# Keeping the split FFN gate and up weights in DRAM so the second pass over token blocks reloads them

A Trainium2 kernel in raw Bass, reviewed for correctness before it was run.

## The reference

~~~python
import numpy as np
import jax
import jax.numpy as jnp
def _softmax(x, axis=-1):
    return jax.nn.softmax(x, axis=axis)
def _gelu(x):
    return jax.nn.gelu(x, approximate=True)
def _silu(x):
    return jax.nn.silu(x)
def _sigmoid(x):
    return jax.nn.sigmoid(x)
def _layernorm(x, axis=-1, eps=1e-05):
    m = jnp.mean(x, axis=axis, keepdims=True)
    v = jnp.var(x, axis=axis, keepdims=True)
    return (x - m) / jnp.sqrt(v + eps)
def _scatter_add(tgt, idx, src, axis=0):
    return tgt.at[idx].add(src)
def _segment_sum(src, seg, n):
    return jax.ops.segment_sum(src, seg, n)
kernel_name = 'mk_seq_postln_d1_jaxref_r4_c45933'
def setup_inputs(seed: int=0):
    np.random.seed(seed)
    _w = jnp.asarray
    def _L0_attn_setup():
        import jax, jax.numpy as jnp
        import numpy as np
        K_FACTOR = 0.5
        key = jax.random.key(seed)
        k1, k2, k3, k4 = jax.random.split(key, 4)
        B, S, H, I = (1, 512, 1024, 2752)
        x = jax.random.normal(k1, (B, S, H), dtype=jnp.float32)
        w_gate = jax.random.normal(k2, (I, H), dtype=jnp.float32) * 0.02
        w_up = jax.random.normal(k3, (I, H), dtype=jnp.float32) * 0.02
        w_down = jax.random.normal(k4, (H, I), dtype=jnp.float32) * 0.02
        return {'x': x, 'w_gate': w_gate, 'w_up': w_up, 'w_down': w_down}
    _L0_attn_in = _L0_attn_setup()
    def _L0_ffn_setup():
        import jax, jax.numpy as jnp
        import numpy as np
        LORA_SCALING = 1.0 / 2.0
        def _qlora_linear(x, wq, A, B):
            w = jnp.tile(wq, (1, 4))
            base = x @ w.T
            lora = x @ A.T @ B.T
            return base + lora * LORA_SCALING
        key = jax.random.key(seed)
        ks = jax.random.split(key, 10)
        d, h, r = (1024, 2752, 2)
        return {'x': jax.random.normal(ks[0], (16, 1, d), dtype=jnp.float32), 'w1q': jax.random.normal(ks[1], (h, d // 4), dtype=jnp.float32) * 0.02, 'a1': jax.random.normal(ks[2], (r, d), dtype=jnp.float32) * 0.02, 'b1': jax.random.normal(ks[3], (h, r), dtype=jnp.float32) * 0.02, 'w3q': jax.random.normal(ks[4], (h, d // 4), dtype=jnp.float32) * 0.02, 'a3': jax.random.normal(ks[5], (r, d), dtype=jnp.float32) * 0.02, 'b3': jax.random.normal(ks[6], (h, r), dtype=jnp.float32) * 0.02, 'w2q': jax.random.normal(ks[7], (d, h // 4), dtype=jnp.float32) * 0.02, 'a2': jax.random.normal(ks[8], (r, h), dtype=jnp.float32) * 0.02, 'b2': jax.random.normal(ks[9], (d, r), dtype=jnp.float32) * 0.02}
    _L0_ffn_in = _L0_ffn_setup()
    _d = {'L0_attn_x': _L0_attn_in['x'], 'L0_attn_w_gate': _L0_attn_in['w_gate'], 'L0_attn_w_up': _L0_attn_in['w_up'], 'L0_attn_w_down': _L0_attn_in['w_down'], 'L0_ffn_w1q': _L0_ffn_in['w1q'], 'L0_ffn_a1': _L0_ffn_in['a1'], 'L0_ffn_b1': _L0_ffn_in['b1'], 'L0_ffn_w3q': _L0_ffn_in['w3q'], 'L0_ffn_a3': _L0_ffn_in['a3'], 'L0_ffn_b3': _L0_ffn_in['b3'], 'L0_ffn_w2q': _L0_ffn_in['w2q'], 'L0_ffn_a2': _L0_ffn_in['a2'], 'L0_ffn_b2': _L0_ffn_in['b2']}
    _x0 = _d['L0_attn_x']
    _d['L0_attn_x'] = jax.random.normal(jax.random.fold_in(jax.random.key(seed), 1), (2, 1024, 1024), dtype=_x0.dtype)
    del _x0
    return _d
def reference(L0_attn_x, L0_attn_w_gate, L0_attn_w_up, L0_attn_w_down, L0_ffn_w1q, L0_ffn_a1, L0_ffn_b1, L0_ffn_w3q, L0_ffn_a3, L0_ffn_b3, L0_ffn_w2q, L0_ffn_a2, L0_ffn_b2):
    def _L0_attn_ref(x, w_gate, w_up, w_down):
        import jax, jax.numpy as jnp
        import numpy as np
        K_FACTOR = 0.5
        s = jax.nn.silu(jnp.einsum('bsh,ih->bsi', x, w_gate))
        B, S, I = s.shape
        k = int(K_FACTOR * I)
        _, idx = jax.lax.top_k(-jnp.abs(s), k)
        flat = s.reshape(B * S, I)
        rows = jnp.arange(B * S)[:, None]
        flat = flat.at[rows, idx.reshape(B * S, k)].set(0.0)
        s = flat.reshape(B, S, I)
        s = s * jnp.einsum('bsh,ih->bsi', x, w_up)
        return jnp.einsum('bsi,hi->bsh', s, w_down)
    def _L0_ffn_ref(x, w1q, a1, b1, w3q, a3, b3, w2q, a2, b2):
        import jax, jax.numpy as jnp
        import numpy as np
        LORA_SCALING = 1.0 / 2.0
        def _qlora_linear(x, wq, A, B):
            w = jnp.tile(wq, (1, 4))
            base = x @ w.T
            lora = x @ A.T @ B.T
            return base + lora * LORA_SCALING
        gate = jax.nn.silu(_qlora_linear(x, w1q, a1, b1))
        up = _qlora_linear(x, w3q, a3, b3)
        return _qlora_linear(gate * up, w2q, a2, b2)
    x = L0_attn_x
    x = _layernorm(x + _L0_attn_ref(x, L0_attn_w_gate, L0_attn_w_up, L0_attn_w_down), axis=-1)
    x = _layernorm(x + _L0_ffn_ref(x, L0_ffn_w1q, L0_ffn_a1, L0_ffn_b1, L0_ffn_w3q, L0_ffn_a3, L0_ffn_b3, L0_ffn_w2q, L0_ffn_a2, L0_ffn_b2), axis=-1)
    return x
_drawn_inputs = setup_inputs
def setup_inputs(seed=0):
    import zlib
    import numpy as np
    out = dict(_drawn_inputs(seed))
    spreads = {}
    factors = {'L0_ffn_a1': 8.0,
     'L0_ffn_b1': 8.0,
     'L0_ffn_a3': 8.0,
     'L0_ffn_b3': 8.0,
     'L0_ffn_a2': 8.0,
     'L0_ffn_b2': 8.0}
    for name, (base, spread) in spreads.items():
        noise = np.random.default_rng([zlib.crc32(name.encode()), seed]).standard_normal(out[name].shape)
        drawn = base * np.exp(spread * noise) if base else spread * noise
        out[name] = jnp.asarray(drawn.astype(out[name].dtype))
    for name, factor in factors.items():
        out[name] = (out[name] * factor).astype(out[name].dtype)
    return out
~~~

## The kernel before

This version passed the check below.

Parts that the change does not touch are left out, as marked.

~~~python
from contextlib import ExitStack
import concourse.bass as bass
from concourse import mybir
F32 = mybir.dt.float32
F32R = mybir.dt.float32r
I8 = mybir.dt.int8
I32 = mybir.dt.int32
ALU = mybir.AluOpType
ACT = mybir.ActivationFunctionType
AX = mybir.AxisListType
P = 128
TOK, H, I = 2048, 1024, 2752
TB = 512
NB = TOK // TB
NT = TB // P
KH = H // P
CW = 512
WIDTHS = (CW, CW, CW, CW, 384, 320)
NJ = len(WIDTHS)
FIRST = [sum(WIDTHS[:j]) for j in range(NJ)]
assert sum(WIDTHS) == I
EW = 344
KEEP_FROM = I // 2
NC = -(-I // P)
TAIL = I - (NC - 1) * P
SQ = 32
GROUPS = P // SQ
RING = 5
SETS = [list(range(FIRST[j] // P, -(-(FIRST[j] + WIDTHS[j]) // P))) for j in range(NJ)]
ROUNDS = 6
BIG = 1.0e30
EPS = 1e-5
NG = NJ * KH
ND = 2 * NC
Y_ROWS = NT * H // TB
YC = NC - Y_ROWS
J_Y = next(j for j in range(NJ) if SETS[j][-1] >= YC)
J_ORDER = list(range(J_Y, NJ)) + list(range(J_Y - 1, -1, -1))
D_ORDER = [c for j in J_ORDER for c in SETS[j][::-1]]
Y_USED = 2 * (NC - SETS[J_Y][0])
assert TAIL == P // 2 and sorted(D_ORDER) == list(range(NC))
J_LAST = [J_Y - 1] + [j for j in J_ORDER if j != J_Y - 1]
D_LAST = [c for j in J_LAST for c in SETS[j][::-1]]
Y_USED_LAST = Y_USED + 2 * len(SETS[J_Y - 1])
XF_BANKS = ((4, 6, 5), (2, 3, 7), (5, 6, 7), (5, 6, 7))
XA = (0, 1, 0, 0)
FOLDED = [(0, 0), (0, 1), (1, 0), (1, 1), (0, 2), (1, 2), (2, 0), (2, 1), (2, 2), (3, 0), (3, 1), (3, 2)]
Q4 = 4
HQ = H // Q4
KQ = HQ // P
IQ = I // Q4
CQ = -(-IQ // P)
LASTQ = IQ - (CQ - 1) * P
PAIR = 2 * LASTQ
R = 2
LORA = 0.5
STEPS = (CQ - 1) * Q4 + Q4 // 2
IB = (CQ - 1) * Q4 * P + Q4 // 2 * PAIR
T2 = PAIR
LR = T2 + R
assert T2 % 32 == 0 and LR <= P
NW2 = 2 * CQ
UP = 32
QUAD = (0, UP, 2 * UP, 3 * UP)
LX = QUAD[-1] + 3 * R
PAIRS = STEPS // 2
FOLDS = 2 * CQ
SENT_0 = (16, 20, 24, 32, 36, 43)
CAST_0 = (21, 25, 29, 37, 41, 47)
A_AT, A_LAST = (8, 11, 12, 13), (6, 8, 10, 12)
TOKENS_AT, TOKENS_LAST = (14, 15, 21, 24), (13, 14, 24, 28)
STORE_AT, STORE_LAST = (19, 22, 30, 31), (22, 25, 30, 35)
# ... lines 73 to 91 left out
LAST_D = down_at(NB - 1)
# ... lines 93 to 99 left out
def number(h, p, bb):
    return 2 * PAIRS * h + 2 * p + bb
def ends(p):
    return p % 2 == 1 or p == PAIRS - 1
def place(m):
    c = m // Q4
# ... lines 106 to 108 left out
        self.eng, self.sem, self.base, self.n, self.outer = eng, sem, 0, 0, []
    def mark(self, ins):
        ins.then_inc(self.sem, 1)
        self.n += 1
        return self
    def done(self):
        self.eng.wait_ge(self.sem, self.base + self.n)
    def done_apart(self, passed):
        self.done()
        self.eng.sem_inc(passed, 1)
    def loop(self, i, per):
        self.outer.append((self.base, self.n))
        self.base, self.n = self.base + self.n + i * per, 0
    def end(self, per, count):
        assert self.n == per, (self.n, per)
        base, n = self.outer.pop()
        self.base, self.n = base, n + per * count
def program(nc, xT, xtok, wg, wu, wd, w13, w2, arow, a2, b1, b3, out):
    x1 = nc.dram_tensor("x1", (NB, P, NT, H), F32, kind="Internal").ap()
    folded = nc.dram_tensor("folded", (3, P, NT * HQ), F32, kind="Internal").ap()
    turning = nc.dram_tensor("turning", (NB, NJ, P, NT * CW), F32, kind="Internal").ap()
    with ExitStack() as ctx:
        def sem(name):
            return ctx.enter_context(nc.semaphore(name))
        room = 212600
        arena = ctx.enter_context(nc.sbuf_tensor("arena", [P, room], I8))
        start = nc.sbuf_base - room if nc.sbuf_base >= room else 0
        at = {"next": start}
        def sb(name, shape, dt, size, offset=None):
            n = size
            for d in shape[1:]:
                n *= d
            o = at["next"] if offset is None else offset
            if offset is None:
                at["next"] = -(-(o + n) // 32) * 32
                assert at["next"] <= start + room, (name, at["next"] - start)
            at[name] = o
            return nc.alloc_sbuf_tensor_at(name, shape, dt, offset=o)
        v = sb("v", [P, NT, I], F32, 4)
        hTh = sb("hTh", [P, NC * TB], F32R, 4)
        hTl = sb("hTl", [P, NC * TB], F32R, 4)
        squares = sb("squares", [P, NC * TB], F32, 4, offset=at["hTh"])
        landed = sb("landed", [P, NC * TB], F32, 4, offset=at["hTl"])
        s0 = sb("s0", [P, NT * I], F32, 4, offset=at["hTh"])
        w0 = sb("w0", [P, NT * I], F32, 4, offset=at["hTl"])
        xTh = sb("xTh", [P, KH, TB], F32R, 4)
        xTl = sb("xTl", [P, KH, TB], F32R, 4)
        wh = sb("wh", [P, RING * CW], F32R, 4)
        wl = sb("wl", [P, RING * CW], F32R, 4)
        x_in_place = sb("x_in_place", [P, KH, TB], F32, 4, offset=at["xTl"])
        w_in_place = sb("w_in_place", [P, RING * CW], F32, 4, offset=at["wl"])
        sgn = sb("sgn", [P, NT, I], I8, 1)
        junkd = sb("junkd", [P, I], I8, 1)
        junka = sb("junka", [P, I // 2], I8, 1)
        ident = sb("ident", [P, P], F32, 4)
        y = sb("y", [P, NT, H], F32, 4, offset=at["hTh"] + YC * TB * 4)
        scr = sb("scr", [P, I // 2], F32, 4)
        mags = sb("mags", [P, NT, NJ], F32, 4)
# ... lines 167 to 189 left out
        dots = sb("dots", [P, NB, NT, 2, R], F32, 4)
        xt = (sb("xt0", [P, H], F32, 4, offset=at["scr"]), sb("xt1", [P, H], F32, 4, offset=at["junkd"]))
        assert at["junkd"] + 4 * H <= at["ident"]
        junkx = sb("junkx", [P, H], I8, 1, offset=at["scr"] + 4 * H)
        assert at["scr"] + 5 * H <= at["mags"]
        over = {"at": at["v"]}
        def put(name, shape, dt):
# ... lines 197 to 200 left out
            over["at"] = -(-(o + n) // 32) * 32
            return sb(name, shape, dt, 4, offset=o)
        w2h = put("w2h", [P, CQ, H], F32R)
        b13 = put("b13", [P, IB], F32R)
# ... lines 205 to 210 left out
        w2l = put("w2l", [P, CQ, H], F32R)
        w2_in_place = sb("w2_in_place", [P, CQ, H], F32, 4, offset=at["w2l"])
        xa = put("xa", [P, 2, H], F32)
        assert over["at"] <= at["wh"]
        over["at"] = at["hTh"]
        xsh = put("xsh", [P, 2, KQ, TB], F32R)
        xsl = put("xsl", [P, 2, KQ, TB], F32R)
        lx = put("lx", [P, 2, TB], F32R)
        acc = put("acc", [P, 2, R, TB], F32)
        assert over["at"] <= at["y"]
        over["at"] = at["hTl"]
        hq0h = put("hq0h", [P, CQ, TB], F32R)
        hq0l = put("hq0l", [P, CQ, TB], F32R)
        hq1h = put("hq1h", [P, CQ, TB], F32R)
        w13l = put("w13l", [P, 2, 2, 512], F32R)
        assert over["at"] <= at["xTh"]
        over["at"] = at["wh"]
        hq1l = put("hq1l", [P, CQ, TB], F32R)
        w13h = put("w13h", [P, 2, 2, 512], F32R)
        assert over["at"] <= at["sgn"]
        hqh, hql = (hq0h, hq1h), (hq0l, hq1l)
        fold = (sb("fold0", [P, CQ, TB], F32, 4, offset=at["hq0l"]), sb("fold1", [P, CQ, TB], F32, 4, offset=at["hq1l"]))
        w13_in_place = sb("w13_in_place", [P, 2, 2, 512], F32, 4, offset=at["w13l"])
        ya = (sb("ya0", [P, 2, H], F32, 4, offset=at["w13l"]), sb("ya1", [P, 2, H], F32, 4, offset=at["w13h"]))
        over["at"] = at["sgn"]
        arow2 = put("arow2", [P, 2, H], F32)
        rep2 = put("rep2", [P, NT, P], F32)
        arow1 = put("arow1", [P, H], F32)
        arows = (arow2[:, 0, :], arow2[:, 1, :], arow1[:, :], xa[:, 1, :])
        assert over["at"] <= at["ident"]
        over["at"] = at["sgn"]
        sg = put("sg", [P, 2, TB], F32)
        h2 = put("h2", [P, 2, TB], F32)
        over["at"] = at["sgn"]
        braw = put("braw", [P, IB], F32)
        assert over["at"] <= at["ident"]
        over["at"] = at["scr"]
        rest = put("rest", [P, TB], F32)
        sel = put("sel", [P, R, LR], F32)
        assert over["at"] <= at["mags"]
        halves = sb("halves", [P, H // 2], F32, 4, offset=at["rest"])
        def down_done(name, h):
            c = (at[name] - at[h]) // (TB * 4)
            assert c <= YC
# ... lines 255 to 257 left out
        psum = ctx.enter_context(nc.psum_tensor("banks", [P, 8, 512], F32))
        banks = [psum[:, i, :] for i in range(8)]
        raw_in = [sem(f"raw_in{i}") for i in range(RING)]
        w13_in = [[sem(f"w13_in{i}{w}") for w in range(2)] for i in range(2)]
        x_raw = [sem(f"x_raw{i}") for i in range(KH)]
        x_hi, x_lo = sem("x_hi"), sem("x_lo")
        w2_raw = [sem(f"w2_raw{i}") for i in range(NW2)]
        w2_hi, w2_lo = sem("w2_hi"), sem("w2_lo")
        hi_done, lo_done, pe_used = sem("hi_done"), sem("lo_done"), sem("pe_used")
        g_done, g_freed = sem("g_done"), sem("g_freed")
        u0_copied, w0_ready = sem("u0_copied"), sem("w0_ready")
        u_done, u_freed = sem("u_done"), sem("u_freed")
        squares_done, t_hi, t_lo = sem("squares_done"), sem("t_hi"), sem("t_lo")
        t_out = sem("t_out")
        t_in = [sem(f"t_in{i}") for i in range(2)]
        d_done, d_evac = sem("d_done"), sem("d_evac")
        probe, signs = sem("probe"), sem("signs")
        flag_ready = sem("flag_ready")
        x_in, ve_ready, rstd_ready, nb_ready, norm_done, x1_out = (
            sem("x_in"), sem("ve_ready"), sem("rstd_ready"), sem("nb_ready"), sem("norm_done"), sem("x1_out"))
        small_in, b_zero, b_in, b_ready, sel_ready = (
            sem("small_in"), sem("b_zero"), sem("b_in"), sem("b_ready"), sem("sel_ready"))
        w13_hi, w13_lo, w13_used = sem("w13_hi"), sem("w13_lo"), sem("w13_used")
        l_ready = sem("l_ready")
        gg_done, uu_done, s_done, h_done, f_done = (
            sem("gg_done"), sem("uu_done"), sem("s_done"), sem("h_done"), sem("f_done"))
        a_in, tok_done, xf_out, xf_in = sem("a_in"), sem("tok_done"), sem("xf_out"), sem("xf_in")
        xt_in = [sem(f"xt_in{i}") for i in range(2)]
        rep_zero = sem("rep_zero")
        rep_ready, xf_turned, xs0_hi, xs0_ready = sem("rep_ready"), sem("xf_turned"), sem("xs0_hi"), sem("xs0_ready")
        acc_ready, t2_done, t2_hi, t2_ready = sem("acc_ready"), sem("t2_done"), sem("t2_hi"), sem("t2_ready")
        qh_done, ql_done, e_done, e_evac, out_done = (
            sem("qh_done"), sem("ql_done"), sem("e_done"), sem("e_evac"), sem("out_done"))
        y_in = [sem(f"y_in{i}") for i in range(2)]
        y1_in = [sem(f"y1_in{t}") for t in range(NT)]
        passed_dve, passed_pool, passed_pe, passed_sp = (
            sem("passed_dve"), sem("passed_pool"), sem("passed_pe"), sem("passed_sp"))
        exact_s = sem("exact_s")
        consts, dve_s, act_s, pool_s = sem("consts"), sem("dve_s"), sem("act_s"), sem("pool_s")
        block = ctx.enter_context(nc.Block())
        FRONT, BACK = slice(0, NT - 1), slice(NT - 1, NT)
        def ring(n, cols=CW):
            return slice(n % RING * CW, n % RING * CW + cols)
        J_A = next(j for j in range(NJ) if FIRST[j] + width(j) > I - H)
# ... lines 302 to 315 left out
        def _(sp):
            def load(n, src, cols):
                if n >= RING:
                    sp.wait_ge(pe_used, n - RING + 1)
                sp.sem_inc(passed_sp, 1)
                sp.dma_start(w_in_place[:, ring(n, cols)], src).then_inc(raw_in[n % RING], 16)
            def load_gu(w, base, i):
                load(base + i, w[i, :, 0:width(i // KH)], width(i // KH))
            def load_x(b, k):
                if b:
                    sp.wait_ge(pe_used, gate_at(b) - KH + k + 1)
                sp.sem_inc(passed_sp, 1)
                sp.dma_start(x_in_place[:, k, :], xT[b, :, k * TB:(k + 1) * TB]).then_inc(x_raw[k], 16)
            def send_squares(b, n):
                for j, k, back in sent_at(b, n):
                    o, m = SETS[j][0] * TB, len(SETS[j]) * P
                    bounce = turning[b, j, :, 0:GROUPS * m]
                    if k == 0:
                        sp.wait_ge(squares_done, NT * (NJ * b + j + 1))
                        sp.sem_inc(passed_sp, 1)
                        sp.dma_start(bounce, squares[:, o:o + GROUPS * m]).then_inc(t_out, 16)
                    if back:
                        sp.wait_ge(t_out, 16 * (NJ * b + j + 1))
                        sp.sem_inc(passed_sp, 1)
                        for a in back:
                            sp.dma_start(landed[SQ * a:SQ * (a + 1), o:o + GROUPS * m].rearrange("p (g m) -> p g m", g=GROUPS),
                                         bounce.rearrange("(g p) (a m) -> a p g m", g=GROUPS, a=GROUPS)[a])\
                                .then_inc(t_in[j % 2], 16)
            def load_a_row(b, c):
                sp.wait_ge(squares_done, NT * NJ * b)
                sp.sem_inc(passed_sp, 1)
                sp.dma_start(v[:, c, I - H:I], arow[:, c, :]).then_inc(a_in, 16)
            def load_tokens(b, t):
                n = NT * b + t
                sp.wait_ge(x1_out, 16 * NT * (b + 1))
                if n >= 2:
                    sp.sem_inc(passed_sp, 1)
                    sp.wait_ge(xf_out, 16 * (n - 1))
                sp.sem_inc(passed_sp, 1)
                sp.dma_start(xt[n % 2][:, :], x1[b, :, t, :]).then_inc(xt_in[n % 2], 16)
            def store_folded(b, t):
                n = NT * b + t
                sp.wait_ge(tok_done, n + 1)
                sp.sem_inc(passed_sp, 1)
                sp.dma_start(folded[b, :, t * HQ:(t + 1) * HQ], xt[n % 2][:, 0:HQ]).then_inc(xf_out, 16)
            def tokens_at(b, i, a_at, store_at, load_at):
# ... lines 362 to 391 left out
            def x_tiles(b):
                sp.wait_ge(pe_used, down_at(b) + (Y_USED if b < NB - 1 else Y_USED_LAST))
                sp.sem_inc(passed_sp, 1)
                sp.dma_start(y[:, :, :], xtok[b, :, :, :]).then_inc(x_in, 16)
            load_gate(0)
# ... lines 397 to 416 left out
            def load_a_late(c):
                if c < 2:
                    sp.wait_ge(acc_ready, 2)
                elif c == 2:
                    sp.wait_ge(b_ready, 2)
                    sp.wait_ge(xf_out, 16 * NT * (NB - 1))
                else:
                    sp.wait_ge(xf_turned, 6)
                sp.sem_inc(passed_sp, 1)
                sp.dma_start(arows[c], arow[:, c, :]).then_inc(a_in, 16)
            def load_xf(b):
                sp.wait_ge(xf_out, 16 * NT * (b + 1))
                sp.sem_inc(passed_sp, 1)
                if b == 2:
                    sp.wait_ge(xf_turned, 2)
                    sp.sem_inc(passed_sp, 1)
                sp.dma_start(xa[:, XA[b], :], folded[b, :, :]).then_inc(xf_in, 16)
            def load_13(h, p):
                n = PAIRS * h + p
                if n >= 2:
                    sp.wait_ge(w13_used, n - 1)
                else:
                    sp.wait_ge(pe_used, LAST_D + Y_USED_LAST)
                if h and p < 2:
                    sp.sem_inc(passed_sp, 1)
                    sp.wait_ge(out_done, 16 * NT * (2 * h - 1))
                for w in range(2):
                    sp.sem_inc(passed_sp, 1)
                    sp.dma_start(w13_in_place[:, n % 2, w, :], w13[p, w, :, :]).then_inc(w13_in[n % 2][w], 16)
            def load_y(b):
                if b % 2 == 0:
                    sp.wait_ge(w13_used, PAIRS * (b // 2 + 1))
                    sp.sem_inc(passed_sp, 1)
                    for i in range(2):
                        sp.dma_start(ya[i][:, :, :], x1[b, :, 2 * i:2 * i + 2, :]).then_inc(y_in[0], 16)
                else:
                    sp.wait_ge(out_done, 16 * NT * (b - 1))
                    sp.sem_inc(passed_sp, 1)
                    sp.dma_start(y[:, :, :], x1[b, :, :, :]).then_inc(y_in[1], 16)
            def load_y1(t):
                sp.wait_ge(x1_out, 16 * NT * NB)
                sp.wait_ge(tok_done, NT * (NB - 1) + t + 1)
                sp.sem_inc(passed_sp, 1)
                sp.dma_start(y[:, t, :], x1[1, :, t, :]).then_inc(y1_in[t], 16)
            for d in range(ND):
                load_d(NB - 1, d)
                send_squares(NB - 1, NG + d)
                tokens_at(NB, d, A_LAST, STORE_LAST, TOKENS_LAST)
                if d == 5:
                    sp.wait_ge(pe_used, LAST_D)
                if 5 <= d < 5 + 2 * NW2 and d % 2:
                    load_w2((d - 5) // 2)
                if 12 <= d < 18:
                    load_b((d - 12) // 2, d % 2)
                if d == 18:
                    load_small()
                if d in (33, 35):
                    load_xf((d - 33) // 2)
                if d == 34:
                    x_tiles(NB - 1)
            for p in range(2):
                load_13(0, p)
            for h in range(2):
                for p in range(2, PAIRS):
                    load_13(h, p)
                    if h == 0 and p == PAIRS - 2:
                        load_xf(2)
                        for c in (2, 3):
                            load_a_late(c)
                    if h and p == PAIRS - 2:
                        load_y(3)
                load_y(2 * h)
                if h == 0:
                    for c in range(2):
                        load_a_late(c)
                    for t in range(2):
                        load_y1(t)
                    for p in range(2):
                        load_13(1, p)
                    for t in range(2, NT):
                        load_y1(t)
            sp.wait_ge(out_done, 16 * NT * NB)
        @block.gpsimd
        def _(pool):
            nc.gpsimd.memset(ident[:], 0.0).then_inc(pool_s, 1)
            pool.wait_ge(pool_s, 1)
            nc.gpsimd.affine_select(out=ident[:], in_=ident[:], compare_op=ALU.not_equal, fill=1.0, base=0,
                                    pattern=[[-1, P]], channel_multiplier=1).then_inc(consts, 1)
            nc.gpsimd.iota(iota8[:], pattern=[[1, 8]], base=0, channel_multiplier=0,
                           allow_small_or_imprecise_dtypes=True).then_inc(consts, 1)
            nc.gpsimd.memset(mhalf[:], -0.5).then_inc(pool_s, 1)
            pool.wait_ge(pool_s, 2)
# ... lines 509 to 555 left out
                        inv_std(b - 1)
            for d in range(ND):
                low_d(NB - 1, d)
                if d >= ND - NW2:
                    e = d - (ND - NW2)
                    c, sl, rows = e // 2, slice((e % 2) * 512, (e % 2 + 1) * 512), rows2_of(e // 2)
                    pool.wait_ge(w2_hi, e + 1)
                    less(w2h[0:rows, c, sl], w2l[0:rows, c, sl], w2_in_place[0:rows, c, sl], w2_lo)
            def low_13(h, p):
                n = PAIRS * h + p
                for w in range(2):
                    pool.wait_ge(w13_hi, 2 * n + w + 1)
                    less(w13h[:, n % 2, w, :], w13l[:, n % 2, w, :], w13_in_place[:, n % 2, w, :], w13_lo)
            def low_q(h, c, bb):
                rows = rows_of(c)
                pool.wait_ge(qh_done, FOLDS * h + 2 * c + bb + 1)
                nc.gpsimd.tensor_tensor(hql[bb][0:rows, c, :], fold[bb][0:rows, c, :], hqh[bb][0:rows, c, :].bitcast(F32),
                                        ALU.subtract).then_inc(ql_done, 1)
            def pairs(h):
                for p in range(PAIRS):
                    if p < PAIRS - 1:
                        low_13(h, p + 1)
                    if p and ends(p - 1):
                        low_q(h, (p - 1) // 2, 1)
                    if ends(p):
                        low_q(h, p // 2, 0)
                low_q(h, CQ - 1, 1)
            low_13(0, 0)
            pairs(0)
            inv_std(NB - 1)
            inv_std(NB)
            low_13(1, 0)
            inv_std(NB + 1)
            pairs(1)
            inv_std(NB + 2)
            inv_std(2 * NB - 1, FRONT)
            inv_std(2 * NB, BACK)
        @block.scalar
        def _(act):
            st = Steps(act, act_s)
            def high(landed, count, hi, piece):
                act.wait_ge(landed, count)
                nc.scalar.copy(hi, piece).then_inc(hi_done, 1)
            def high_ring(n, cols):
                high(raw_in[n % RING], 16 * (n // RING + 1), wh[:, ring(n, cols)], w_in_place[:, ring(n, cols)])
            def high_gu(base, i):
                high_ring(base + i, width(i // KH))
            def high_d(b, d):
                high_ring(down_at(b) + d, CW)
            def high_x(b, k):
                act.wait_ge(x_raw[k], 16 * b + 16)
                nc.scalar.copy(xTh[:, k, :], x_in_place[:, k, :]).then_inc(x_hi, 1)
# ... lines 608 to 724 left out
            for d in range(ND):
# ... lines 726 to 731 left out
                if d >= ND - NW2 - 2 and d < ND - 2:
# ... lines 733 to 735 left out
                    nc.scalar.copy(w2h[0:rows, c, sl], w2_in_place[0:rows, c, sl]).then_inc(w2_hi, 1)
            def high_13(h, p):
                n = PAIRS * h + p
                for w in range(2):
                    act.wait_ge(w13_in[n % 2][w], 16 * (n // 2 + 1))
                    if n == 0 and w == 0:
                        act.wait_ge(pe_used, USED2)
                    nc.scalar.copy(w13h[:, n % 2, w, :], w13_in_place[:, n % 2, w, :]).then_inc(w13_hi, 1)
            def high_xf(b, k):
                act.wait_ge(xf_turned, FOLDED.index((b, k)) + 1)
                nc.scalar.copy(xsh[:, b % 2, k, :], banks[XF_BANKS[b][k]]).then_inc(xs0_hi, 1)
            def high_t2(b):
                act.wait_ge(t2_done, b + 1)
                if b >= 2:
                    act.wait_ge(e_done, 2 * NT * (b - 1))
                nc.scalar.copy(hqh[b % 2][T2:LR, CQ - 1, :], banks[4][T2:LR, :]).then_inc(t2_hi, 1)
            def replicate(b):
                act.wait_ge(tok_done, NT * (b + 1))
                act.wait_ge(rep_zero, 1)
                for i in range(2):
                    for g in range(3):
                        part = rep2[:, :, 2 * UP * i:2 * UP * (i + 1)].rearrange("p t (w c) -> p t w c", w=2)
                        nc.scalar.copy(part[:, :, :, R * g:R * (g + 1)], dots[:, b, :, :, :]).then_inc(rep_ready, 1)
            def high_q(h, c, bb):
                rows = rows_of(c)
                act.wait_ge(f_done, FOLDS * h + 2 * c + bb + 1)
                nc.scalar.copy(hqh[bb][0:rows, c, :], fold[bb][0:rows, c, :]).then_inc(qh_done, 1)
            def pairs(h):
                for p in range(PAIRS):
                    if p < PAIRS - 1:
                        high_13(h, p + 1)
                    rows = rows_of(p // 2)
                    for bb in range(2):
                        s = number(h, p, bb)
                        if p == bb == 0:
                            if h == 0:
                                act.wait_ge(b_ready, 2)
                            else:
                                act.wait_ge(tok_done, NT * NB)
                        act.wait_ge(gg_done, 2 * (s + 1))
                        if s:
                            act.wait_ge(h_done, s)
                        nc.scalar.activation(sg[0:rows, :, :], psum[0:rows, 4 * (s % 2):4 * (s % 2) + 2, :], ACT.Silu)\
                            .then_inc(s_done, 1)
                        if bb == 1 and ends(p):
                            high_q(h, p // 2, 0)
                        if bb == 0 and p and ends(p - 1):
                            high_q(h, (p - 1) // 2, 1)
                        if h and p in (4, 5):
                            if p == 4 and bb == 0:
                                act.wait_ge(nb_ready, NB + 2)
                            norm_out(1, 2 * (p - 4) + bb)
                high_q(h, CQ - 1, 1)
            def second(b):
                if b != 1:
                    high_t2(b)
                if b == 0:
                    for k in range(KQ):
                        high_xf(2, k)
                    act.wait_ge(nb_ready, NB)
                    for t in range(NT):
                        norm_x1(NB - 1, t)
                if b % 2:
                    act.wait_ge(nb_ready, NB + b)
                    for t in range(NT):
                        norm_out(b - 1, t)
                        if b == 1 and t == 1:
                            high_t2(b)
                if b == 1:
                    high_13(1, 0)
                    replicate(3)
                    for k in range(KQ):
                        high_xf(3, k)
            high_13(0, 0)
            for b in range(2):
                for k in range(KQ):
                    high_xf(b, k)
            pairs(0)
            second(0)
            second(1)
            pairs(1)
            second(2)
            second(3)
            for n, tiles in ((2 * NB - 1, range(NT - 1)), (2 * NB, (NT - 1,))):
                act.wait_ge(nb_ready, n + 1)
                for t in tiles:
                    norm_out(NB - 1, t)
        @block.vector
        def _(dve):
            st = Steps(dve, dve_s)
            es = Steps(dve, exact_s)
            EXACT = 2 + 31 * (5 + NT) + NT + 1 + NT * (1 + 7 * (I // EW))
            V = nc.vector
# ... lines 829 to 879 left out
            def search(b):
# ... lines 881 to 909 left out
                Q = I // 2
# ... lines 911 to 1220 left out
            def take_out(b, t):
                if b == 1:
                    dve.wait_ge(y1_in[t], 16)
                elif t == 0:
                    dve.wait_ge(y_in[b % 2], 16 if b == 3 else 32 * (b // 2 + 1))
                for n in range(2):
# ... lines 1227 to 1229 left out
            def pairs(h):
                for p in range(PAIRS):
                    for bb in range(2):
                        pair(h, p, bb)
                        if p == PAIRS - 1:
                            sums_done()
            def second(b):
# ... lines 1237 to 1254 left out
                if b == 0:
# ... lines 1256 to 1265 left out
                    late_dots(1)
                elif b == 1:
                    take_out(1, 0)
                    late_folds(2)
# ... lines 1270 to 1300 left out
        def _(pe):
# ... lines 1302 to 1322 left out
            def silu_taken(b, n):
                pe.wait_ge(g_freed, 4 * NJ * (b + 1) + n)
                pe.sem_inc(passed_pe, 1)
            def copied(n):
                pe.wait_ge(u0_copied, n)
            def taken_up(b, n):
                pe.wait_ge(u_freed, 8 + 4 * NJ * b + n)
                pe.sem_inc(passed_pe, 1)
            def gate(b):
                def freed(j, t):
# ... lines 1333 to 1349 left out
            def up(b):
                def waits(j, t):
                    if j < 2:
                        pe.wait_ge(d_evac, 8 * (b - 1) + 4 * j + t + 1)
                        pe.sem_inc(passed_pe, 1)
                    pe.wait_ge(u_freed, 4 * NJ * b + 4 * j + t + 1)
                for j in range(NJ):
                    chunk(b, up_at(b), j, u_done, lambda t: waits(j, t))
            def down(b, bank_waits):
                for d in range(ND):
# ... lines 1360 to 1362 left out
                    if n == 0 and j is not None:
                        pe.wait_ge(t_lo, NT * (NJ * b + j + 1))
                        pe.sem_inc(passed_pe, 1)
                    w = ring(down_at(b) + d)
                    for t in range(NT):
# ... lines 1368 to 1391 left out
            def turn_folded(b, k):
                bank = XF_BANKS[b][k]
                if b < 2:
                    pe.wait_ge(d_evac, 8 * (NB - 1) + 4 * (bank % 2) + bank // 2 + 1)
                elif b == 2:
                    pe.wait_ge(h_done, 2 * PAIRS)
                elif k < KQ:
                    pe.wait_ge(xs0_ready, KQ * 2 + k + 1)
                else:
                    pe.wait_ge(l_ready, 3)
                pe.sem_inc(passed_pe, 1)
                if k == KQ:
                    pe.wait_ge(rep_ready, 6 * (b + 1) if b >= 2 else 12)
                elif b == 3:
                    pe.wait_ge(tok_done, NT * NB)
                else:
# ... lines 1408 to 1415 left out
            def pair(h, p, bb):
                s, c, rows, n = number(h, p, bb), p // 2, rows_of(p // 2), PAIRS * h + p
                if p == 0 and h == 0:
                    pe.wait_ge(xs0_ready, KQ * (bb + 1))
                    if bb == 0:
                        pe.wait_ge(d_evac, 8 * NB)
                    else:
                        pe.wait_ge(l_ready, 2)
                    pe.sem_inc(passed_pe, 1)
                elif p == 0:
                    if bb == 0:
                        pe.wait_ge(xs0_ready, 3 * KQ)
                        pe.wait_ge(l_ready, 3)
                    else:
                        pe.wait_ge(xs0_ready, 4 * KQ)
                    pe.sem_inc(passed_pe, 1)
                    if bb:
                        pe.wait_ge(t2_ready, 2)
                    pe.sem_inc(passed_pe, 1)
                xh, xl = xsh[:, bb, :, :], xsl[:, bb, :, :]
                for w in range(2):
                    if bb == 0:
                        pe.wait_ge(w13_lo, 2 * n + w + 1)
                        pe.sem_inc(passed_pe, 1)
                    if p:
                        pe.wait_ge((s_done, h_done)[w], s - 1)
                        pe.sem_inc(passed_pe, 1)
                    for i in range(2):
                        if h and p == bb == 0:
                            pe.wait_ge(e_evac, 4 * NT - 3 + 2 * w + i)
                            pe.sem_inc(passed_pe, 1)
                        if h and p == 0 and bb == w == i == 1:
                            pe.wait_ge(l_ready, 4)
                            pe.sem_inc(passed_pe, 1)
                        if h == p == bb == i == 0 and w == 1:
                            pe.wait_ge(xs0_ready, 2 * KQ)
                            pe.sem_inc(passed_pe, 1)
                        dst = banks[4 * (s % 2) + 2 * w + i][0:rows, :]
                        for k in range(KQ):
                            mm = slice(k * 256 + i * P, k * 256 + i * P + rows)
                            ins = three(dst, w13h[:, n % 2, w, mm], w13l[:, n % 2, w, mm], xh[:, k, :], xl[:, k, :],
                                        k == 0, False)
                if bb == 1:
                    ins.then_inc(w13_used, 1)
                if h == p == bb == 0:
                    pe.wait_ge(l_ready, 1)
                    pe.sem_inc(passed_pe, 1)
                for i in range(2):
                    mm = slice((2 * p + i) * P, (2 * p + i) * P + rows) if p < PAIRS - 1 else \
                        slice(2 * p * P + i * rows, 2 * p * P + (i + 1) * rows)
                    for w, done in enumerate((gg_done, uu_done)):
# ... lines 1467 to 1469 left out
            def low_rank_h(b):
                pe.wait_ge(acc_ready, b + 1)
                pe.sem_inc(passed_pe, 1)
                if b % 2 == 0:
                    pe.wait_ge(s_done, number(b // 2, PAIRS - 1, 1) + 1)
                else:
                    pe.wait_ge(t2_ready, b)
                pe.sem_inc(passed_pe, 1)
                for r in range(R):
                    ins = nc.tensor.matmul(banks[4][0:LR, :], sel[:, r, :], acc[:, b % 2, r, :], start=r == 0, stop=r == R - 1)
                ins.then_inc(t2_done, 1)
            def down_2(b):
                h, bb = b // 2, b % 2
                def bank_waits(t):
                    if bb == 0 and t < 2:
                        pe.wait_ge(h_done, number(h, PAIRS - 1, 0) + 1)
                    else:
                        pe.wait_ge(e_evac, 2 * (NT * b + t - 1))
                    pe.sem_inc(passed_pe, 1)
                def product(t, n, c):
                    rows, w, tt = rows2_of(c), slice(n * 512, (n + 1) * 512), slice(t * P, (t + 1) * P)
# ... lines 1491 to 1498 left out
                pe.wait_ge(ql_done, FOLDS * h + 2 * (CQ - 1) + bb)
                pe.sem_inc(passed_pe, 1)
                all_but_last(0, 0)
                all_but_last(0, 1)
# ... lines 1503 to 1509 left out
                pe.wait_ge(t2_ready, b + 1)
                pe.sem_inc(passed_pe, 1)
                product(0, 0, CQ - 1)
                product(0, 1, CQ - 1)
# ... lines 1514 to 1530 left out
            for h in range(2):
                for p in range(PAIRS):
                    for bb in range(2):
                        pair(h, p, bb)
                for bb in range(2):
                    down_2(2 * h + bb)
def kernel(L0_attn_x, L0_attn_w_gate, L0_attn_w_up, L0_attn_w_down, L0_ffn_w1q, L0_ffn_a1, L0_ffn_b1, L0_ffn_w3q,
# ... lines 1538 to 1552 left out
    def by_step(a):
# ... lines 1554 to 1561 left out
        return out.reshape(CQ, Q4 * P, *rest)
    w13 = np.stack([by_step(np.asarray(w).reshape(I, KQ, P)) for w in (L0_ffn_w1q, L0_ffn_w3q)])
    w13 = w13.transpose(1, 0, 3, 4, 2)
    pieces = np.zeros((PAIRS, 2, P, KQ, 2, P), w13.dtype)
    for m in range(STEPS):
        c, q, rows = place(m)
        pieces[m // 2, :, :, :, m % 2, :rows] = w13[c, :, :, :, q * rows:(q + 1) * rows].transpose(0, 2, 1, 3)
    def low_b(b):
        return np.ascontiguousarray(by_step(np.asarray(b)).reshape(CQ * Q4 * P, R)[:IB].T)
# ... lines 1571 to 1583 left out
    arrays = {"in_xT": xT, "in_xtok": xtok, "in_wg": by_piece(L0_attn_w_gate), "in_wu": by_piece(L0_attn_w_up),
              "in_wd": np.concatenate([turned(L0_attn_w_down), turned(L0_attn_w_down)[I - TAIL:]]), "in_w13": pieces.reshape(PAIRS, 2, P, KQ * 2 * P), "in_w2": w2,
              "in_arow": arow, "in_a2": a2p,
              "in_b1": low_b(L0_ffn_b1), "in_b3": low_b(L0_ffn_b3)}
    nc = bacc.Bacc("TRN2", target_bir_lowering=False, num_devices=1)
    aps = [nc.dram_tensor(n, a.shape, F32, kind="ExternalInput").ap() for n, a in arrays.items()]
    o = nc.dram_tensor("out_y", (NB, P, NT, H), F32, kind="ExternalOutput").ap()
# ... lines 1591 to 1595 left out
~~~

## The change

The second FFN pass uses the same gate and up weights as the first, so their split into a rounded high part and a remainder need not be computed twice. In the first pass the sync queue stores both parts of each piece into a new DRAM tensor, `split13`. In the second pass it loads them straight into the high and low slots, and the TensorE waits on the load semaphores. The ScalarE copies and GpSimd subtractions of the second pass are dropped.

~~~diff
--- before.py
+++ after.py
@@ -125,8 +125,9 @@
         self.base, self.n = base, n + per * count
 def program(nc, xT, xtok, wg, wu, wd, w13, w2, arow, a2, b1, b3, out):
     x1 = nc.dram_tensor("x1", (NB, P, NT, H), F32, kind="Internal").ap()
     folded = nc.dram_tensor("folded", (3, P, NT * HQ), F32, kind="Internal").ap()
+    split13 = nc.dram_tensor("split13", (PAIRS, 2, 2, P, 512), F32, kind="Internal").ap()
     turning = nc.dram_tensor("turning", (NB, NJ, P, NT * CW), F32, kind="Internal").ap()
     with ExitStack() as ctx:
         def sem(name):
             return ctx.enter_context(nc.semaphore(name))
@@ -230,8 +231,9 @@
         assert over["at"] <= at["sgn"]
         hqh, hql = (hq0h, hq1h), (hq0l, hq1l)
         fold = (sb("fold0", [P, CQ, TB], F32, 4, offset=at["hq0l"]), sb("fold1", [P, CQ, TB], F32, 4, offset=at["hq1l"]))
         w13_in_place = sb("w13_in_place", [P, 2, 2, 512], F32, 4, offset=at["w13l"])
+        w13_high = sb("w13_high", [P, 2, 2, 512], F32, 4, offset=at["w13h"])
         ya = (sb("ya0", [P, 2, H], F32, 4, offset=at["w13l"]), sb("ya1", [P, 2, H], F32, 4, offset=at["w13h"]))
         over["at"] = at["sgn"]
         arow2 = put("arow2", [P, 2, H], F32)
         rep2 = put("rep2", [P, NT, P], F32)
@@ -276,8 +278,9 @@
         x_in, ve_ready, rstd_ready, nb_ready, norm_done, x1_out = (
             sem("x_in"), sem("ve_ready"), sem("rstd_ready"), sem("nb_ready"), sem("norm_done"), sem("x1_out"))
         small_in, b_zero, b_in, b_ready, sel_ready = (
             sem("small_in"), sem("b_zero"), sem("b_in"), sem("b_ready"), sem("sel_ready"))
+        w13_out = sem("w13_out")
         w13_hi, w13_lo, w13_used = sem("w13_hi"), sem("w13_lo"), sem("w13_used")
         l_ready = sem("l_ready")
         gg_done, uu_done, s_done, h_done, f_done = (
             sem("gg_done"), sem("uu_done"), sem("s_done"), sem("h_done"), sem("f_done"))
@@ -439,11 +442,24 @@
                     sp.wait_ge(pe_used, LAST_D + Y_USED_LAST)
                 if h and p < 2:
                     sp.sem_inc(passed_sp, 1)
                     sp.wait_ge(out_done, 16 * NT * (2 * h - 1))
+                if h == 0 and p >= 2:
+                    sp.sem_inc(passed_sp, 1)
+                    sp.wait_ge(w13_out, 16 * 4 * (p - 1))
                 for w in range(2):
                     sp.sem_inc(passed_sp, 1)
-                    sp.dma_start(w13_in_place[:, n % 2, w, :], w13[p, w, :, :]).then_inc(w13_in[n % 2][w], 16)
+                    if h == 0:
+                        sp.dma_start(w13_in_place[:, n % 2, w, :], w13[p, w, :, :]).then_inc(w13_in[n % 2][w], 16)
+                    else:
+                        sp.dma_start(w13_high[:, n % 2, w, :], split13[p, w, 0]).then_inc(w13_in[n % 2][w], 16)
+                        sp.dma_start(w13_in_place[:, n % 2, w, :], split13[p, w, 1]).then_inc(w13_in[n % 2][w], 16)
+            def keep_13(p):
+                sp.wait_ge(w13_lo, 2 * (p + 1))
+                for w in range(2):
+                    sp.sem_inc(passed_sp, 1)
+                    sp.dma_start(split13[p, w, 0], w13_high[:, p % 2, w, :]).then_inc(w13_out, 16)
+                    sp.dma_start(split13[p, w, 1], w13_in_place[:, p % 2, w, :]).then_inc(w13_out, 16)
             def load_y(b):
                 if b % 2 == 0:
                     sp.wait_ge(w13_used, PAIRS * (b // 2 + 1))
                     sp.sem_inc(passed_sp, 1)
@@ -475,17 +491,23 @@
                 if d == 34:
                     x_tiles(NB - 1)
             for p in range(2):
                 load_13(0, p)
+            keep_13(0)
             for h in range(2):
                 for p in range(2, PAIRS):
                     load_13(h, p)
+                    if h == 0:
+                        keep_13(p - 1)
                     if h == 0 and p == PAIRS - 2:
                         load_xf(2)
                         for c in (2, 3):
                             load_a_late(c)
                     if h and p == PAIRS - 2:
                         load_y(3)
+                if h == 0:
+                    keep_13(PAIRS - 1)
+                    sp.wait_ge(w13_out, 16 * 4 * PAIRS)
                 load_y(2 * h)
                 if h == 0:
                     for c in range(2):
                         load_a_late(c)
@@ -572,9 +594,9 @@
                 nc.gpsimd.tensor_tensor(hql[bb][0:rows, c, :], fold[bb][0:rows, c, :], hqh[bb][0:rows, c, :].bitcast(F32),
                                         ALU.subtract).then_inc(ql_done, 1)
             def pairs(h):
                 for p in range(PAIRS):
-                    if p < PAIRS - 1:
+                    if h == 0 and p < PAIRS - 1:
                         low_13(h, p + 1)
                     if p and ends(p - 1):
                         low_q(h, (p - 1) // 2, 1)
                     if ends(p):
@@ -583,9 +605,8 @@
             low_13(0, 0)
             pairs(0)
             inv_std(NB - 1)
             inv_std(NB)
-            low_13(1, 0)
             inv_std(NB + 1)
             pairs(1)
             inv_std(NB + 2)
             inv_std(2 * NB - 1, FRONT)
@@ -761,9 +782,9 @@
                 act.wait_ge(f_done, FOLDS * h + 2 * c + bb + 1)
                 nc.scalar.copy(hqh[bb][0:rows, c, :], fold[bb][0:rows, c, :]).then_inc(qh_done, 1)
             def pairs(h):
                 for p in range(PAIRS):
-                    if p < PAIRS - 1:
+                    if h == 0 and p < PAIRS - 1:
                         high_13(h, p + 1)
                     rows = rows_of(p // 2)
                     for bb in range(2):
                         s = number(h, p, bb)
@@ -801,9 +822,9 @@
                         norm_out(b - 1, t)
                         if b == 1 and t == 1:
                             high_t2(b)
                 if b == 1:
-                    high_13(1, 0)
+                    pass
                     replicate(3)
                     for k in range(KQ):
                         high_xf(3, k)
             high_13(0, 0)
@@ -1433,10 +1454,13 @@
                         pe.wait_ge(t2_ready, 2)
                     pe.sem_inc(passed_pe, 1)
                 xh, xl = xsh[:, bb, :, :], xsl[:, bb, :, :]
                 for w in range(2):
-                    if bb == 0:
+                    if bb == 0 and h == 0:
                         pe.wait_ge(w13_lo, 2 * n + w + 1)
+                        pe.sem_inc(passed_pe, 1)
+                    elif bb == 0:
+                        pe.wait_ge(w13_in[n % 2][w], 16 * ((PAIRS + 1 - n % 2) // 2) + 32 * ((p + 2) // 2 if p % 2 == 0 else (p + 1) // 2))
                         pe.sem_inc(passed_pe, 1)
                     if p:
                         pe.wait_ge((s_done, h_done)[w], s - 1)
                         pe.sem_inc(passed_pe, 1)
~~~

## The check

The check is the build for the chip, then a run in the instruction-level simulator with its race detector on. The run must end, and the outputs must be finite and agree with the reference within bounds. The ways it can end:

A. it passes
B. a data race: two accesses to the same memory (SBUF, PSUM or DRAM) that nothing orders, a PSUM bank conflict among them
C. a semaphore race: a wait that different increments can meet, or an increment or clear that is not ordered with a wait and can change what the wait sees
D. deadlock or hang: instructions wait on each other for ever, whether the build finds the cycle, the simulator stops, or the run times out
E. NaN or inf turns up in an output or on the way
F. wrong values: finite, but they differ from the reference by more than the check allows
G. a read of memory that was never written or still holds another tile's data, or an access out of bounds
H. the build refuses the kernel: no space, an operand or instruction that the hardware rules do not allow, or a check of the builder such as low-precision accumulation
I. the chip stops the program with an error

## The review, before the run

The figures used are PAIRS = 11, KQ = 2, NT = NB = 4, two slots, and n = 11h + p.

**Load semaphore counts.** In the first pass slot 0 gets p = 0, 2, …, 10, six loads or 96. Slot 1 gets five loads or 80. In the second pass each load adds 32 to `w13_in[n % 2][w]`. The base `16 * ((PAIRS + 1 - n % 2) // 2)` gives 96 for slot 0 and 80 for slot 1. With n = 11 + p, even p lands in slot 1 and `(p+2)//2` counts 1, 2, …. Odd p lands in slot 0 and `(p+1)//2` counts 1, 2, …. Each wait therefore needs both DMAs in full. The next load of that slot is held by `sp.wait_ge(w13_used, n - 1)`, so no later increment can fill the count.

**`w13_out`.** `keep_13` adds 64 per piece. Before `load_13(0, p)` exactly keeps 0 to p-2 have been issued, and the wait is 64(p-1), their full sum. The last wait is 704 = 64·11, after `keep_13(PAIRS - 1)`. No partial count can satisfy either wait.

**First-pass slot reuse.** `keep_13` waits `w13_lo` ≥ 2(p+1). GpSimd reached that count after `w13_hi`, so both halves are written. Piece p+2 overwrites the low slot only after `w13_out`. ScalarE overwrites the high slot only after that load's `w13_in`, so it is ordered too. TensorE reading beside the stores is read against read.

**Second-pass overwrite.** `w13_high` shares bytes with `w13h` and `ya1`, and `w13_in_place` with `w13l` and `ya0`. `load_y(0)` now follows the full `w13_out` wait and `w13_used` ≥ 11. The first two second-pass loads wait `out_done` ≥ 64, when all four tiles of block 0 have left `ya`. Later loads wait for the TensorE. `load_y(2)` waits `w13_used` ≥ 22.

**DRAM.** Every `split13` region is written once and read only after 704. All 512 columns and 128 rows are written, because `pieces` starts as zeros.

**Deadlock.** The new wait in `keep_13(p)` is implied by the `w13_used` wait that SP took next in the old order, since the TensorE needs `w13_lo` before it uses the piece. ScalarE and GpSimd lose waits and gain none. No visible wait on `w13_hi` or `w13_lo` remains for the second pass.

**Orderings the old path gave for free.** `pair(1, 0, ·)` keeps explicit waits for its banks: `e_evac` 13 to 16 for banks 0–3, and `xs0_ready`, `t2_ready` and `l_ready` for banks 4–7. `replicate(3)` has `tok_done` and `rep_zero`. `high_xf(3, k)` has `xf_turned`, which follows the first pass in TensorE order. `fold`, `hqh` and `hql` are rewritten only behind second-pass TensorE results, which follow `down_2(1)`.

**Least trusted place.** The old `low_13(1, 0)` held GpSimd behind ScalarE's `norm_out(0, ·)` before `inv_std(NB + 1)`. `high_t2(1)` is issued after tile 1, so tiles 2 and 3 of `norm_out(0)` may still be pending when block 1's statistics arrive. If the scale and bias tiles were single and unguarded, this would now race.

The statistics code is left out, but the same hazard stood elsewhere in the version that passed. `inv_std(NB + 2)` is followed at once by `inv_std(2 * NB - 1, FRONT)`, while `norm_out(2, ·)` runs after `high_t2(3)`. There `load_y(3)` waits only for blocks 0 and 1. A guard or separate buffers must already cover that case, and probably this one.

**Numerics and build.** Both parts travel as F32 bytes, so the rounded values return bit for bit. The DMA does no cast. SBUF use is unchanged because `w13_high` is an alias. Partial indexing as in `split13[p, w, 0]` resembles the existing `rearrange(...)[a]`. A float32r operand now comes from a DMA through an F32 alias, which leaves a small risk of a builder check.

Chances: A 80%, B 8%, C 2%, D 2%, E 1%, F 2%, G 1%, H 4%, I 0%.

Forecast: A

## The result

The version read memory that it had not written, or went out of bounds.

~~~text
RuntimeError: Attempt to read data for sbuf tensor w13_high_118 (id: 76) accessed memory that's potentially conflicting with
  - w13h_114 (line 147, 
~~~

## The repair

A later version passed the same check. Against the failing version:

~~~diff
--- before.py
+++ after.py
@@ -226,19 +226,18 @@
         w13l = put("w13l", [P, 2, 2, 512], F32R)
         assert over["at"] <= at["xTh"]
         over["at"] = at["wh"]
         hq1l = put("hq1l", [P, CQ, TB], F32R)
         w13h = put("w13h", [P, 2, 2, 512], F32R)
         assert over["at"] <= at["sgn"]
         hqh, hql = (hq0h, hq1h), (hq0l, hq1l)
         fold = (sb("fold0", [P, CQ, TB], F32, 4, offset=at["hq0l"]), sb("fold1", [P, CQ, TB], F32, 4, offset=at["hq1l"]))
         w13_in_place = sb("w13_in_place", [P, 2, 2, 512], F32, 4, offset=at["w13l"])
-        w13_high = sb("w13_high", [P, 2, 2, 512], F32, 4, offset=at["w13h"])
         ya = (sb("ya0", [P, 2, H], F32, 4, offset=at["w13l"]), sb("ya1", [P, 2, H], F32, 4, offset=at["w13h"]))
         over["at"] = at["sgn"]
         arow2 = put("arow2", [P, 2, H], F32)
         rep2 = put("rep2", [P, NT, P], F32)
         arow1 = put("arow1", [P, H], F32)
         arows = (arow2[:, 0, :], arow2[:, 1, :], arow1[:, :], xa[:, 1, :])
         assert over["at"] <= at["ident"]
         over["at"] = at["sgn"]
         sg = put("sg", [P, 2, TB], F32)
@@ -445,26 +444,26 @@
                     sp.wait_ge(out_done, 16 * NT * (2 * h - 1))
                 if h == 0 and p >= 2:
                     sp.sem_inc(passed_sp, 1)
                     sp.wait_ge(w13_out, 16 * 4 * (p - 1))
                 for w in range(2):
                     sp.sem_inc(passed_sp, 1)
                     if h == 0:
                         sp.dma_start(w13_in_place[:, n % 2, w, :], w13[p, w, :, :]).then_inc(w13_in[n % 2][w], 16)
                     else:
-                        sp.dma_start(w13_high[:, n % 2, w, :], split13[p, w, 0]).then_inc(w13_in[n % 2][w], 16)
-                        sp.dma_start(w13_in_place[:, n % 2, w, :], split13[p, w, 1]).then_inc(w13_in[n % 2][w], 16)
+                        sp.dma_start(w13h[:, n % 2, w, :].bitcast(F32), split13[p, w, 0]).then_inc(w13_in[n % 2][w], 16)
+                        sp.dma_start(w13l[:, n % 2, w, :].bitcast(F32), split13[p, w, 1]).then_inc(w13_in[n % 2][w], 16)
             def keep_13(p):
                 sp.wait_ge(w13_lo, 2 * (p + 1))
                 for w in range(2):
                     sp.sem_inc(passed_sp, 1)
-                    sp.dma_start(split13[p, w, 0], w13_high[:, p % 2, w, :]).then_inc(w13_out, 16)
-                    sp.dma_start(split13[p, w, 1], w13_in_place[:, p % 2, w, :]).then_inc(w13_out, 16)
+                    sp.dma_start(split13[p, w, 0], w13h[:, p % 2, w, :].bitcast(F32)).then_inc(w13_out, 16)
+                    sp.dma_start(split13[p, w, 1], w13l[:, p % 2, w, :].bitcast(F32)).then_inc(w13_out, 16)
             def load_y(b):
                 if b % 2 == 0:
                     sp.wait_ge(w13_used, PAIRS * (b // 2 + 1))
                     sp.sem_inc(passed_sp, 1)
                     for i in range(2):
                         sp.dma_start(ya[i][:, :, :], x1[b, :, 2 * i:2 * i + 2, :]).then_inc(y_in[0], 16)
                 else:
                     sp.wait_ge(out_done, 16 * NT * (b - 1))
                     sp.sem_inc(passed_sp, 1)
~~~

## Which parts matter

Each of these was run through the same check:

- only the part of the repair at lines 454 to 455 (from `sp.dma_start(w13_high[:, n % 2, w, :], split13[p, w, 0]).then_inc(w13_`) of the failing version: read memory that it had not written, or went out of bounds, as before
- only the part of the repair at lines 460 to 461 (from `sp.dma_start(split13[p, w, 0], w13_high[:, p % 2, w, :]).then_inc(w13_`) of the failing version: read memory that it had not written, or went out of bounds ("RuntimeError: Attempt to read data for sbuf tensor w13h_114 (id: 72) accessed memory that's potentially conflicting with /   - w13_high_118 (line 147, ")
- the repair without its part at lines 235 to 235 (from `w13_high = sb("w13_high", [P, 2, 2, 512], F32, 4, offset=at["w13h"])`) of the failing version: passed the check

## Why

The fault is one of names over shared bytes. `w13_high = sb("w13_high", [P, 2, 2, 512], F32, 4, offset=at["w13h"])` makes a second SBUF tensor at the address of `w13h`. The change then reads under one name what was written under the other, in both directions. The simulator refuses a read by a `dma_start` or a matmul through an SBUF tensor whose bytes another tensor wrote last.

**First pass, storing.**
- ScalarE writes the high part with `nc.scalar.copy(w13h[:, n % 2, w, :], w13_in_place[:, n % 2, w, :]).then_inc(w13_hi, 1)`, so those bytes belong to `w13h`.
- The sync queue issues both loads of its first loop, then `keep_13(0)`. That waits for `w13_lo` at 2.
- Its first store is `sp.dma_start(split13[p, w, 0], w13_high[:, p % 2, w, :]).then_inc(w13_out, 16)`. In the code this is the first read through `w13_high`, a name nothing has written yet.
- The message matches: a read of `w13_high_118` conflicts with `w13h_114`. Line 147, given for the conflicting tensor, counts out to the `alloc_sbuf_tensor_at` call in `sb`.

**The low part has the same shape.** `less(...)` puts the remainder in `w13l` after reading `w13_in_place`. The next store then reads `w13_in_place`, although `w13l` was written last. The run stopped before showing this.

**Second pass, loading.** The DMAs write `w13_high` and `w13_in_place`, while TensorE reads `w13h[:, n % 2, w, mm]` and `w13l[:, n % 2, w, mm]` in `three`. With the ScalarE and GpSimd steps gone, nothing writes `w13h` or `w13l` between the load and the matmul.

The version that passed also aliased `w13_in_place` onto `w13l`. It stayed legal because each visible read used the name of the last write: DMA to `w13_in_place`, `less` reads `w13_in_place` and writes `w13l`, TensorE reads `w13l`.

**What the part runs decide.**
- With only the loads changed (454 to 455), the run failed as before, so the stores alone are enough to fail.
- With only the stores changed (460 to 461), the run got past that error. It then failed on a read of `w13h_114` against `w13_high_118`, which is the load direction.
- With both pairs changed but the declaration kept, it passed. Removing the `w13_high` line is therefore tidying only.

Both pairs are needed. They use the owning tensors with a view of the dtype, `w13h[...].bitcast(F32)` and `w13l[...].bitcast(F32)`, so these stores and loads use the names that ScalarE and GpSimd write in the first pass and that TensorE reads. The first-pass load still goes through `w13_in_place`.

The repair alters no address, wait, count or dtype width: the same bytes move at the same points. It brings the program within the simulator's rule and does not correct a misplaced transfer. The semaphores and the layout of `split13` play no part in the failure. Dropping the ScalarE and GpSimd steps matters through the names alone, in the second pass. The repaired version keeps all of these parts of the change and passed with the race detector on.

**Not settled.** No run changed the `w13h` line of a pair without its `w13l` line, so the low half is shown only by the same reasoning. The message is cut off and names no trip.

## On a chip

Probably only the checker objects. In the code both names stand for the same SBUF offset and 4-byte elements, and the repair moves the same bytes under the same waits, so the address gives a chip no cause to object. No run on a chip is shown.

## The review in hindsight

The forecast was A, with G at 1%. The step that stopped short is "GpSimd reached that count after `w13_hi`, so both halves are written." That is true as an ordering, but they were written as `w13h` and `w13l`, while `keep_13` reads them as `w13_high` and `w13_in_place`.

The review noted that "`w13_high` shares bytes with `w13h` and `ya1`" and in that paragraph treated the sharing as a matter of ordering. It assumed that any name over the bytes may read them. Asking, for each read, which tensor object wrote those bytes last would have found both directions. `w13_high` has no writer at all in the first pass.

The old code also showed a form that passes the check. `low_q` reads a float32r tensor as `hqh[bb][0:rows, c, :].bitcast(F32)`, with no second tensor declared for it.

The remark that a float32r operand "now comes from a DMA through an F32 alias" stood at the second-pass loads, one of the two faulty pairs, but expected a builder check (H, 4%).

The counts and orderings it checked were not contradicted: the repair leaves the waits alone and passes.

## What to carry to other kernels

Where two SBUF tensors are allocated over the same bytes, check for every read that the tensor it names is the one that wrote those bytes last. Correct semaphores do not satisfy this simulator if the names differ. When a change removes an engine step between a load and its reader, check whether that step was also what rewrote the bytes under the reader's name. To move a tensor's bytes under another dtype of the same width, a `bitcast` view of that tensor, on the store and on the load alike, is the form that passed here. The view neither converts nor orders anything, so the values and the waits still have to be checked.
